# Decoder block: the constant term of the Taylor softmax taken out of the attention matmuls, and the encoder projection row broadcast through DRAM

A Trainium2 kernel in Tile, reviewed for correctness before it was run.

## The reference

~~~python
import numpy as np
import jax
import jax.numpy as jnp
def _softmax(x, axis=-1):
    return jax.nn.softmax(x, axis=axis)
def _gelu(x):
    return jax.nn.gelu(x, approximate=True)
def _silu(x):
    return jax.nn.silu(x)
def _sigmoid(x):
    return jax.nn.sigmoid(x)
def _layernorm(x, axis=-1, eps=1e-05):
    m = jnp.mean(x, axis=axis, keepdims=True)
    v = jnp.var(x, axis=axis, keepdims=True)
    return (x - m) / jnp.sqrt(v + eps)
def _scatter_add(tgt, idx, src, axis=0):
    return tgt.at[idx].add(src)
def _segment_sum(src, seg, n):
    return jax.ops.segment_sum(src, seg, n)
kernel_name = 'mk_decoder_preln_d1_seqx_r4_c02fbc'
def setup_inputs(seed: int=0):
    np.random.seed(seed)
    _w = jnp.asarray
    def _rec_inputs():
        import jax
        import jax.numpy as jnp
        _rk = jax.random.key(seed)
        x = -0.0003929 + 0.9999 * jax.random.normal(jax.random.fold_in(_rk, 1), (16, 256, 256), jnp.float32)
        _lenS = 256 - jax.random.randint(jax.random.fold_in(_rk, 7), (16,), 0, max(1, 256 // 4) + 1, jnp.int32)
        _lenS2 = 256 - jax.random.randint(jax.random.fold_in(_rk, 8), (16,), 0, max(1, 256 // 4) + 1, jnp.int32)
        _ctx_1024P = jax.random.normal(jax.random.fold_in(_rk, 11), (16, 16, 256), jnp.float32)
        _ctx_1024c = jax.random.dirichlet(jax.random.fold_in(_rk, 511), 0.3 * jnp.ones((16,), jnp.float32), (16, 256))
        _ctx_1024t = jnp.einsum('bsk,bkd->bsd', _ctx_1024c, _ctx_1024P)
        _ctx_1024t = _ctx_1024t * jax.lax.rsqrt(jnp.mean(jnp.square(_ctx_1024t)) + 1e-12) * 0.953939
        ctx_1024 = -1.52775e-05 + 0.999936 * (_ctx_1024t + 0.3 * jax.random.normal(jax.random.fold_in(_rk, 611), (16, 256, 256), jnp.float32))
        return (x, ctx_1024)
    x, ctx_1024 = _rec_inputs()
    def _L0_attn_setup():
        import jax, jax.numpy as jnp
        import numpy as np
        DIMS = 256
        HEAD = 16
        HD = DIMS // HEAD
        EPS = 1e-05
        def _freqs_base():
            hd2 = HD // 2
            top = 2595.0 * jnp.log10(jnp.asarray(1.0 + 4000.0 / 200.0, dtype=jnp.float32))
            mel = jnp.power(10.0, jnp.linspace(0.0, top, hd2, dtype=jnp.float32) / 2595.0) - 1.0
            return 200.0 * mel / 1000.0
        def _rope(x, theta):
            T = x.shape[2]
            freqs = theta / 220.0 * _freqs_base()
            ang = jnp.arange(T, dtype=jnp.float32)[:, None] * freqs
            cos, sin = (jnp.cos(ang), jnp.sin(ang))
            xr = x.reshape(*x.shape[:-1], HD // 2, 2)
            a, b = (xr[..., 0], xr[..., 1])
            rot = jnp.stack([a * cos - b * sin, a * sin + b * cos], axis=-1)
            return rot.reshape(x.shape).astype(x.dtype)
        def _taylor_softmax(x):
            t = 1.0 + x + 0.5 * x * x
            return t / jnp.sum(t, axis=-1, keepdims=True)
        key = jax.random.key(seed)
        ks = jax.random.split(key, 4)
        B, T = (1, 512)
        s = 1.0 / np.sqrt(DIMS)
        return {'x': jax.random.normal(ks[0], (B, T, DIMS), dtype=jnp.float32), 'ln_w': jnp.ones((DIMS,), dtype=jnp.float32), 'ln_b': jnp.zeros((DIMS,), dtype=jnp.float32), 'w_q': jax.random.normal(ks[1], (DIMS, DIMS), dtype=jnp.float32) * s, 'w_kv': jax.random.normal(ks[2], (DIMS, 2 * DIMS), dtype=jnp.float32) * s, 'w_o': jax.random.normal(ks[3], (DIMS, DIMS), dtype=jnp.float32) * s, 'theta': jnp.asarray(10000.0, dtype=jnp.float32)}
    _L0_attn_all = _L0_attn_setup()
    _L0_attn_in = {k: v for k, v in _L0_attn_all.items() if k in ('ln_w', 'ln_b', 'w_q', 'w_kv', 'w_o', 'theta')}
    del _L0_attn_all
    def _L0_xattn_setup():
        import jax, jax.numpy as jnp
        import numpy as np
        DIM = 256
        key = jax.random.key(seed)
        k1, k2, k3, k4 = jax.random.split(key, 4)
        decoder_states = jax.random.normal(k1, (32, 128, DIM), dtype=jnp.float32)
        encoder_states = jax.random.normal(k2, (32, 256, DIM), dtype=jnp.float32)
        bound = 1.0 / np.sqrt(2 * DIM)
        mlp_weight = jax.random.uniform(k3, (1, 2 * DIM), minval=-bound, maxval=bound, dtype=jnp.float32)
        mlp_bias = jax.random.uniform(k4, (1,), minval=-bound, maxval=bound, dtype=jnp.float32)
        return {'decoder_states': decoder_states, 'encoder_states': encoder_states, 'step': 0, 'mlp_weight': mlp_weight, 'mlp_bias': mlp_bias}
    _L0_xattn_all = _L0_xattn_setup()
    _L0_xattn_in = {k: v for k, v in _L0_xattn_all.items() if k in ('mlp_weight', 'mlp_bias')}
    del _L0_xattn_all
    def _L0_ffn_setup():
        import jax, jax.numpy as jnp
        import numpy as np
        H = 256
        M = 128
        E = 16
        TOP_K = 2
        SCALE = 2.5
        NORM_TOPK = True
        B, S = (1, 256)
        def _moe(x, gate_w, w_gate, w_up, w_down, ws_gate, ws_up, ws_down):
            T = x.shape[0]
            shared = jax.nn.silu(x @ ws_gate) * (x @ ws_up) @ ws_down
            scores = jax.nn.sigmoid(x.astype(jnp.float32) @ gate_w.T.astype(jnp.float32))
            topk_w, topk_idx = jax.lax.top_k(scores, TOP_K)
            if NORM_TOPK and TOP_K > 1:
                topk_w = topk_w / (topk_w.sum(-1, keepdims=True) + 1e-20)
            topk_w = topk_w * SCALE
            route = jnp.zeros((T, E), topk_w.dtype).at[jnp.arange(T)[:, None], topk_idx].set(topk_w)
            g = jnp.einsum('th,ehm->etm', x, w_gate)
            u = jnp.einsum('th,ehm->etm', x, w_up)
            eo = jnp.einsum('etm,emh->eth', jax.nn.silu(g) * u, w_down)
            routed = jnp.einsum('te,eth->th', route.astype(x.dtype), eo)
            return routed + shared
        key = jax.random.key(seed)
        ks = jax.random.split(key, 8)
        std = 0.02
        return {'hidden_states': jax.random.normal(ks[0], (B, S, H), jnp.float32), 'gate_w': jax.random.normal(ks[1], (E, H), jnp.float32) * std, 'w_gate': jax.random.normal(ks[2], (E, H, M), jnp.float32) * std, 'w_up': jax.random.normal(ks[3], (E, H, M), jnp.float32) * std, 'w_down': jax.random.normal(ks[4], (E, M, H), jnp.float32) * std, 'ws_gate': jax.random.normal(ks[5], (H, M), jnp.float32) * std, 'ws_up': jax.random.normal(ks[6], (H, M), jnp.float32) * std, 'ws_down': jax.random.normal(ks[7], (M, H), jnp.float32) * std}
    _L0_ffn_all = _L0_ffn_setup()
    _L0_ffn_in = {k: v for k, v in _L0_ffn_all.items() if k in ('gate_w', 'w_gate', 'w_up', 'w_down', 'ws_gate', 'ws_up', 'ws_down')}
    del _L0_ffn_all
    return {'x': x, 'ctx_1024': ctx_1024, 'L0_attn_ln_w': _L0_attn_in['ln_w'], 'L0_attn_ln_b': _L0_attn_in['ln_b'], 'L0_attn_w_q': _L0_attn_in['w_q'], 'L0_attn_w_kv': _L0_attn_in['w_kv'], 'L0_attn_w_o': _L0_attn_in['w_o'], 'L0_attn_theta': _L0_attn_in['theta'], 'L0_xattn_mlp_weight': _L0_xattn_in['mlp_weight'], 'L0_xattn_mlp_bias': _L0_xattn_in['mlp_bias'], 'L0_ffn_gate_w': _L0_ffn_in['gate_w'], 'L0_ffn_w_gate': _L0_ffn_in['w_gate'], 'L0_ffn_w_up': _L0_ffn_in['w_up'], 'L0_ffn_w_down': _L0_ffn_in['w_down'], 'L0_ffn_ws_gate': _L0_ffn_in['ws_gate'], 'L0_ffn_ws_up': _L0_ffn_in['ws_up'], 'L0_ffn_ws_down': _L0_ffn_in['ws_down']}
def reference(x, ctx_1024, L0_attn_ln_w, L0_attn_ln_b, L0_attn_w_q, L0_attn_w_kv, L0_attn_w_o, L0_attn_theta, L0_xattn_mlp_weight, L0_xattn_mlp_bias, L0_ffn_gate_w, L0_ffn_w_gate, L0_ffn_w_up, L0_ffn_w_down, L0_ffn_ws_gate, L0_ffn_ws_up, L0_ffn_ws_down):
    import jax
    import jax.numpy as jnp
    def _L0_attn_ref(x, ln_w, ln_b, w_q, w_kv, w_o, theta):
        import jax, jax.numpy as jnp
        import numpy as np
        DIMS = 256
        HEAD = 16
        HD = DIMS // HEAD
        EPS = 1e-05
        def _freqs_base():
            hd2 = HD // 2
            top = 2595.0 * jnp.log10(jnp.asarray(1.0 + 4000.0 / 200.0, dtype=jnp.float32))
            mel = jnp.power(10.0, jnp.linspace(0.0, top, hd2, dtype=jnp.float32) / 2595.0) - 1.0
            return 200.0 * mel / 1000.0
        def _rope(x, theta):
            T = x.shape[2]
            freqs = theta / 220.0 * _freqs_base()
            ang = jnp.arange(T, dtype=jnp.float32)[:, None] * freqs
            cos, sin = (jnp.cos(ang), jnp.sin(ang))
            xr = x.reshape(*x.shape[:-1], HD // 2, 2)
            a, b = (xr[..., 0], xr[..., 1])
            rot = jnp.stack([a * cos - b * sin, a * sin + b * cos], axis=-1)
            return rot.reshape(x.shape).astype(x.dtype)
        def _taylor_softmax(x):
            t = 1.0 + x + 0.5 * x * x
            return t / jnp.sum(t, axis=-1, keepdims=True)
        B, T, _ = x.shape
        mu = jnp.mean(x, axis=-1, keepdims=True)
        var = jnp.mean(jnp.square(x - mu), axis=-1, keepdims=True)
        h = (x - mu) * jax.lax.rsqrt(var + EPS) * ln_w + ln_b
        q = h @ w_q
        kv = h @ w_kv
        k, v = (kv[..., :DIMS], kv[..., DIMS:])
        def to_heads(t):
            return t.reshape(B, T, HEAD, HD).transpose(0, 2, 1, 3)
        q, k, v = (to_heads(q), to_heads(k), to_heads(v))
        scale = HD ** (-0.5)
        q = _rope(q, theta)
        k = _rope(k, theta)
        qk = jnp.einsum('bhkd,bhqd->bhkq', q, k) * scale
        attn = _taylor_softmax(qk)
        wv = jnp.einsum('bhkq,bhqd->bhkd', attn, v)
        wv = wv.transpose(0, 2, 1, 3).reshape(B, T, DIMS)
        return wv @ w_o
    def _L0_xattn_ref(decoder_states, encoder_states, step, mlp_weight, mlp_bias):
        import jax, jax.numpy as jnp
        import numpy as np
        DIM = 256
        w = mlp_weight[0]
        w_enc, w_dec = (w[:DIM], w[DIM:])
        enc_proj = encoder_states @ w_enc
        dec_proj = decoder_states @ w_dec
        attn = dec_proj[:, :, None] + enc_proj[:, None, :] + mlp_bias[0]
        return attn
    def _L0_ffn_ref(hidden_states, gate_w, w_gate, w_up, w_down, ws_gate, ws_up, ws_down):
        import jax, jax.numpy as jnp
        import numpy as np
        H = 256
        M = 128
        E = 16
        TOP_K = 2
        SCALE = 2.5
        NORM_TOPK = True
        B, S = (1, 256)
        def _moe(x, gate_w, w_gate, w_up, w_down, ws_gate, ws_up, ws_down):
            T = x.shape[0]
            shared = jax.nn.silu(x @ ws_gate) * (x @ ws_up) @ ws_down
            scores = jax.nn.sigmoid(x.astype(jnp.float32) @ gate_w.T.astype(jnp.float32))
            topk_w, topk_idx = jax.lax.top_k(scores, TOP_K)
            if NORM_TOPK and TOP_K > 1:
                topk_w = topk_w / (topk_w.sum(-1, keepdims=True) + 1e-20)
            topk_w = topk_w * SCALE
            route = jnp.zeros((T, E), topk_w.dtype).at[jnp.arange(T)[:, None], topk_idx].set(topk_w)
            g = jnp.einsum('th,ehm->etm', x, w_gate)
            u = jnp.einsum('th,ehm->etm', x, w_up)
            eo = jnp.einsum('etm,emh->eth', jax.nn.silu(g) * u, w_down)
            routed = jnp.einsum('te,eth->th', route.astype(x.dtype), eo)
            return routed + shared
        b, s, h = hidden_states.shape
        x = hidden_states.reshape(-1, h)
        out = _moe(x, gate_w, w_gate, w_up, w_down, ws_gate, ws_up, ws_down)
        return out.reshape(b, s, h)
    x = x + _L0_attn_ref(_layernorm(x, axis=-1), L0_attn_ln_w, L0_attn_ln_b, L0_attn_w_q, L0_attn_w_kv, L0_attn_w_o, L0_attn_theta)
    x = x + _L0_xattn_ref(_layernorm(x, axis=-1), ctx_1024, 0, L0_xattn_mlp_weight, L0_xattn_mlp_bias)
    x = x + _L0_ffn_ref(_layernorm(x, axis=-1), L0_ffn_gate_w, L0_ffn_w_gate, L0_ffn_w_up, L0_ffn_w_down, L0_ffn_ws_gate, L0_ffn_ws_up, L0_ffn_ws_down)
    return x
_drawn_inputs = setup_inputs
def setup_inputs(seed=0):
    import zlib
    import numpy as np
    out = dict(_drawn_inputs(seed))
    spreads = {'L0_attn_ln_w': (1.0, 0.6), 'L0_attn_ln_b': (0.0, 0.1)}
    factors = {'L0_ffn_gate_w': 3.358,
     'L0_ffn_w_gate': 3.144,
     'L0_ffn_w_up': 3.116,
     'L0_ffn_w_down': 3.112,
     'L0_ffn_ws_gate': 5.612,
     'L0_ffn_ws_up': 5.49,
     'L0_ffn_ws_down': 5.504}
    for name, (base, spread) in spreads.items():
        noise = np.random.default_rng([zlib.crc32(name.encode()), seed]).standard_normal(out[name].shape)
        drawn = base * np.exp(spread * noise) if base else spread * noise
        out[name] = jnp.asarray(drawn.astype(out[name].dtype))
    for name, factor in factors.items():
        out[name] = (out[name] * factor).astype(out[name].dtype)
    return out
~~~

## The kernel before

This version passed the check below.

~~~python
import math
from contextlib import ExitStack
import numpy as np
import concourse.bass as bass
import concourse.tile as tile
from concourse import mybir
from concourse._compat import with_exitstack
from concourse.bass import ds, ts
from concourse.masks import make_identity
F32 = mybir.dt.float32
AF = mybir.ActivationFunctionType
ALU = mybir.AluOpType
AX = mybir.AxisListType
PSUM = bass.MemoryType.PSUM
P = 128
EPS = 1e-5
HEADS, HD = 16, 16
TOP_SCALE = 2.5
FREQS_BASE = (
    0.0, 0.10897155106067657, 0.2773171067237854, 0.537386953830719,
    0.9391579627990723, 1.5598368644714355, 2.518697738647461, 4.000000953674316,
)
ROUND = 1.5 * 2.0**23
def two_pi_pieces():
    rest, pieces = 2 * math.pi, []
    for bits in (9, 21, 33):
        piece = math.floor(rest * 2.0**bits) / 2.0**bits
        pieces.append(piece)
        rest -= piece
    return pieces + [rest]
@with_exitstack
def decoder_kernel(
    ctx: ExitStack,
    tc: tile.TileContext,
    x: bass.AP,
    ctx_1024: bass.AP,
    ln_w: bass.AP,
    ln_b: bass.AP,
    w_q: bass.AP,
    w_kv: bass.AP,
    w_o: bass.AP,
    theta: bass.AP,
    mlp_weight: bass.AP,
    mlp_bias: bass.AP,
    gate_w: bass.AP,
    w_gate: bass.AP,
    w_up: bass.AP,
    w_down: bass.AP,
    ws_gate: bass.AP,
    ws_up: bass.AP,
    ws_down: bass.AP,
    out: bass.AP,
):
    nc = tc.nc
    B, T, D = x.shape
    E, _, M = w_gate.shape
    KT = D // P
    TT = T // P
    NT = B * TT
    H2 = 2 * HEADS
    GRP = HEADS // 4
    VW = 32
    HALF = HD // 2
    const = ctx.enter_context(tc.tile_pool(name="const", bufs=1))
    xin = ctx.enter_context(tc.tile_pool(name="xin", bufs=3))
    x_all = const.tile([P, NT, D], F32, name="x_all")
    loaded = {}
    def load(b):
        nc.sync.dma_start(out=x_all[:, ts(b, TT)], in_=x[b].rearrange("(t p) d -> p t d", p=P))
        ct = xin.tile([P, TT, D], F32, tag="c", name=f"c_{b}")
        nc.sync.dma_start(out=ct, in_=ctx_1024[b].rearrange("(t p) d -> p t d", p=P))
        loaded[b] = ct
    load(0)
    theta_bc = const.tile([P, 1], F32, name="theta_bc")
    nc.sync.dma_start(out=theta_bc, in_=theta.partition_broadcast(P))
    lnw_sb = const.tile([P, KT], F32, name="lnw_sb")
    lnb_sb = const.tile([P, KT], F32, name="lnb_sb")
    with nc.allow_non_contiguous_dma(reason="a feature to a partition, once"):
        nc.sync.dma_start(out=lnw_sb, in_=ln_w.rearrange("(k p) -> p k", p=P))
        nc.sync.dma_start(out=lnb_sb, in_=ln_b.rearrange("(k p) -> p k", p=P))
    wqkv = const.tile([P, KT, 3 * D], F32, name="wqkv")
    nc.sync.dma_start(out=wqkv[:, :, 0:D], in_=w_q.rearrange("(k p) f -> p k f", p=P))
    nc.sync.dma_start(out=wqkv[:, :, D : 3 * D], in_=w_kv.rearrange("(k p) f -> p k f", p=P))
    mlp_bc = const.tile([P, 2 * D], F32, name="mlp_bc")
    nc.sync.dma_start(out=mlp_bc, in_=mlp_weight[0].partition_broadcast(P))
    bias_bc = const.tile([P, 1], F32, name="bias_bc")
    nc.sync.dma_start(out=bias_bc, in_=mlp_bias.partition_broadcast(P))
    wo_sb = const.tile([P, KT, D], F32, name="wo_sb")
    for k in range(KT):
        half = w_o[ts(k, P)].rearrange("(j two d) f -> two j d f", two=2, d=HD)
        for i in range(2):
            nc.sync.dma_start(out=wo_sb[ts(i, P // 2), k], in_=half[i])
    gate_sb = const.tile([E, D], F32, name="gate_sb")
    nc.sync.dma_start(out=gate_sb, in_=gate_w)
    wg_sb = const.tile([P, E + 1, KT, M], F32, name="wg_sb")
    wu_sb = const.tile([P, E + 1, KT, M], F32, name="wu_sb")
    wd_sb = const.tile([M, E + 1, D], F32, name="wd_sb")
    def load_experts(part, parts):
        n = E // parts
        es = ds(part * n, n)
        for w_sb, w in ((wg_sb, w_gate), (wu_sb, w_up)):
            for e in range(part * n, part * n + n):
                nc.gpsimd.dma_start(out=w_sb[:, e], in_=w[e].rearrange("(k p) m -> p k m", p=P))
        nc.gpsimd.dma_start(out=wd_sb[:, es], in_=w_down[es].rearrange("e m d -> m e d"))
        if part == 0:
            nc.gpsimd.dma_start(out=wg_sb[:, E], in_=ws_gate.rearrange("(k p) m -> p k m", p=P))
            nc.gpsimd.dma_start(out=wu_sb[:, E], in_=ws_up.rearrange("(k p) m -> p k m", p=P))
            nc.gpsimd.dma_start(out=wd_sb[:, E], in_=ws_down)
    ident = const.tile([P, P], F32, name="ident")
    make_identity(nc, ident)
    ones = const.tile([P, T], F32, name="ones")
    nc.vector.memset(ones, 1.0)
    mask = const.tile([P, 2], F32, name="mask")
    for i in range(2):
        nc.vector.tensor_reduce(
            mask[:, i : i + 1], ident.rearrange("p (j two d) -> p two j d", two=2, d=HD)[:, i],
            AX.XY, ALU.add,
        )
    cosf = const.tile([P, TT, HALF, 2], F32, name="cosf")
    sinf = const.tile([P, TT, HALF, 2], F32, name="sinf")
    with tc.tile_pool(name="rope", bufs=1) as rp:
        def col(name):
            return rp.tile([P, 1], F32, name=name)
        q0, big, hi, lo, rem, th = (col(n) for n in ("q0", "big", "hi", "lo", "rem", "th"))
        inv = 1.0 / 220.0
        nc.vector.tensor_scalar(q0, theta_bc, inv, None, ALU.mult)
        nc.vector.tensor_scalar(big, q0, 4097.0, None, ALU.mult)
        nc.vector.tensor_tensor(lo, big, q0, ALU.subtract)
        nc.vector.tensor_tensor(hi, big, lo, ALU.subtract)
        nc.vector.tensor_tensor(lo, q0, hi, ALU.subtract)
        nc.vector.scalar_tensor_tensor(rem, hi, -220.0, theta_bc, ALU.mult, ALU.add)
        nc.vector.scalar_tensor_tensor(rem, lo, -220.0, rem, ALU.mult, ALU.add)
        nc.vector.scalar_tensor_tensor(th, rem, inv, q0, ALU.mult, ALU.add)
        freqs = rp.tile([P, HALF], F32, name="freqs")
        for j, f in enumerate(FREQS_BASE):
            nc.vector.memset(freqs[:, j : j + 1], f)
        nc.vector.tensor_scalar(freqs, freqs, th, None, ALU.mult)
        pos = rp.tile([P, TT], F32, name="pos")
        nc.gpsimd.iota(
            pos, pattern=[[P, TT]], base=0, channel_multiplier=1,
            allow_small_or_imprecise_dtypes=True,
        )
        def angles(name):
            return rp.tile([P, TT, HALF], F32, name=name)
        r, n, nh, c = (angles(k) for k in ("r", "n", "nh", "c"))
        for t in range(TT):
            nc.vector.tensor_scalar(r[:, t], freqs, pos[:, t : t + 1], None, ALU.mult)
        for near in (False, True):
            nc.vector.tensor_scalar(n, r, 1.0 / (2 * math.pi), ROUND, ALU.mult, ALU.add)
            nc.vector.tensor_scalar(n, n, ROUND, None, ALU.subtract)
            if not near:
                nc.vector.tensor_scalar(nh, n, 2.0**-11, ROUND, ALU.mult, ALU.add)
                nc.vector.tensor_scalar(nh, nh, ROUND, 2.0**11, ALU.subtract, ALU.mult)
                nc.vector.tensor_tensor(n, n, nh, ALU.subtract)
            for piece in two_pi_pieces():
                if not near:
                    nc.vector.scalar_tensor_tensor(r, nh, -piece, r, ALU.mult, ALU.add)
                nc.vector.scalar_tensor_tensor(r, n, -piece, r, ALU.mult, ALU.add)
        top = 3.1415925
        nc.vector.tensor_scalar(r, r, top, -top, ALU.min, ALU.max)
        nc.vector.scalar_tensor_tensor(c, r, -1.0, r, ALU.mult, ALU.max)
        nc.vector.tensor_scalar(c, c, -1.0, math.pi / 2, ALU.mult, ALU.add)
        nc.scalar.activation(r, r, AF.Sin)
        nc.scalar.activation(c, c, AF.Sin)
        for i in range(2):
            nc.vector.tensor_scalar(sinf[:, :, :, i], r, 2.0 * i - 1.0, None, ALU.mult)
            nc.vector.tensor_copy(cosf[:, :, :, i], c)
    h3T = const.tile([P, KT, NT * P], F32, name="h3T")
    gateT = const.tile([P, KT, E], F32, name="gateT")
    vaug_bufs = []
    for i in range(2):
        va = const.tile([P, TT, HEADS, VW], F32, name=f"vaug_{i}")
        nc.gpsimd.memset(va, 0.0)
        nc.gpsimd.memset(va[:, :, :, HD : HD + 1], 1.0)
        vaug_bufs.append(va)
    enc = const.tile([P, NT], F32, name="enc")
    neg_half = const.tile([P, TT], F32, name="neg_half")
    nc.vector.memset(neg_half, -0.5)
    with tc.tile_pool(name="work", bufs=2) as work, tc.tile_pool(
        name="small", bufs=4
    ) as small, tc.tile_pool(name="p_sc", bufs=2, space=PSUM) as p_sc, tc.tile_pool(
        name="p_av", bufs=2, space=PSUM
    ) as p_av, tc.tile_pool(name="p_t", bufs=2, space=PSUM) as p_t:
        def stats(src):
            mv = small.tile([P, TT, 2], F32, tag="mv", name="mv")
            for t in range(TT):
                st = small.tile([P, 6], F32, tag="st", name="st")
                nc.vector.bn_stats(st, src[:, t])
                nc.vector.bn_aggr(mv[:, t], st)
            return mv
        def rsqrt_eps(var):
            r = small.tile([P, TT], F32, tag="rs", name="rs")
            nc.gpsimd.tensor_scalar(r, var, 1.0, EPS, ALU.mult, ALU.add)
            nc.gpsimd.tensor_tensor(r, r, neg_half, ALU.pow)
            return r
        def normed(src, mv, r, tag):
            neg = small.tile([P, TT], F32, tag="neg", name="neg")
            nc.gpsimd.tensor_scalar(neg, mv[:, :, 0], -1.0, 1.0, ALU.mult, ALU.mult)
            h = work.tile([P, TT, D], F32, tag=tag, name=tag)
            for t in range(TT):
                nc.gpsimd.tensor_scalar(
                    h[:, t], src[:, t], neg[:, t : t + 1], r[:, t : t + 1], ALU.add, ALU.mult
                )
            return h
        class Sequence:
            def __init__(self, b):
                self.b = b
                self.x = x_all[:, ts(b, TT)]
            def norms(self, step):
                b = self.b
                if step == 0:
                    if b + 1 < B:
                        load(b + 1)
                    if b < 4:
                        load_experts(b, 4)
                    self.mv = stats(self.x)
                elif step == 1:
                    var = self.mv[:, :, 1]
                    r1 = rsqrt_eps(var)
                    v2 = small.tile([P, TT], F32, tag="v2", name="v2")
                    nc.gpsimd.tensor_tensor(v2, r1, r1, ALU.mult)
                    nc.gpsimd.tensor_tensor(v2, v2, var, ALU.mult)
                    r2 = rsqrt_eps(v2)
                    nc.gpsimd.tensor_tensor(r2, r2, r1, ALU.mult)
                    self.h = normed(self.x, self.mv, r2, "h")
                elif step == 2:
                    ct = loaded.pop(b)
                    for t in range(TT):
                        junk = work.tile([P, D], F32, tag="junk", name="junk_c")
                        nc.vector.scalar_tensor_tensor(
                            junk, ct[:, t], 1.0, mlp_bc[:, 0:D], ALU.mult, ALU.mult,
                            accum_out=enc[:, b * TT + t : b * TT + t + 1],
                        )
            def projections(self, step):
                if step == 0:
                    self.hT = work.tile([P, KT, T], F32, tag="hT", name="hT")
                    tp = p_t.tile([P, KT, T], F32, tag="t", name="tp_h")
                    for k in range(KT):
                        for t in range(TT):
                            nc.tensor.transpose(tp[:, k, ts(t, P)], self.h[:, t, ts(k, P)], ident)
                    for k in range(KT):
                        nc.scalar.activation(
                            self.hT[:, k], tp[:, k], AF.Identity,
                            bias=lnb_sb[:, k : k + 1], scale=lnw_sb[:, k : k + 1],
                        )
                    self.qkr = work.tile([P, TT, 2 * D], F32, tag="qkr", name="qkr", bufs=1)
                elif step in (1, 2):
                    self.project_qk(step - 1)
                elif step == 3:
                    self.va = va = vaug_bufs[self.b % 2]
                    pv = p_t.tile([P, TT, D], F32, tag="t", name="pv")
                    for t in range(TT):
                        for k in range(KT):
                            nc.tensor.matmul(
                                pv[:, t], lhsT=self.hT[:, k, ts(t, P)],
                                rhs=wqkv[:, k, 2 * D : 3 * D],
                                start=(k == 0), stop=(k == KT - 1),
                            )
                    for t in range(TT):
                        nc.scalar.copy(
                            va[:, t, :, 0:HD], pv[:, t].rearrange("p (h d) -> p h d", d=HD)
                        )
                elif step == 5:
                    self.qT = work.tile([P, KT, T], F32, tag="qT", name="qT")
                    nc.scalar.copy(self.qT, self.transposed(0))
                elif step == 6:
                    self.kT = kT = work.tile([P, 2, KT, T], F32, tag="kT", name="kT")
                    tp = self.transposed(D)
                    nc.scalar.activation(kT[:, 0], tp, AF.Copy, scale=mask[:, 0:1])
                    nc.vector.tensor_scalar(kT[:, 1], tp, mask[:, 1:2], None, ALU.mult)
            def project_qk(self, t):
                pq = p_t.tile([P, H2, HALF, 2], F32, tag="t", name="pq")
                pq_flat = pq.rearrange("p h i two -> p (h i two)")
                for k in range(KT):
                    nc.tensor.matmul(
                        pq_flat, lhsT=self.hT[:, k, ts(t, P)], rhs=wqkv[:, k, 0 : 2 * D],
                        start=(k == 0), stop=(k == KT - 1),
                    )
                rot = work.tile([P, H2, HD], F32, tag="rot", name="rot")
                m2 = work.tile([P, H2, HALF, 2], F32, tag="m2", name="m2")
                nc.vector.tensor_tensor(
                    rot, pq.rearrange("p h i two -> p h (i two)"),
                    cosf[:, t].rearrange("p i two -> p (i two)").unsqueeze(1)
                    .to_broadcast([P, H2, HD]),
                    ALU.mult,
                )
                nc.vector.tensor_tensor(
                    m2, pq[:, :, :, ::-1],
                    sinf[:, t].unsqueeze(1).to_broadcast([P, H2, HALF, 2]), ALU.mult,
                )
                nc.gpsimd.tensor_tensor(
                    self.qkr[:, t], rot.rearrange("p h d -> p (h d)"),
                    m2.rearrange("p h i two -> p (h i two)"), ALU.add,
                )
            def transposed(self, first):
                tp = p_t.tile([P, KT, T], F32, tag="t", name="tp_qk")
                for k in range(KT):
                    for t in range(TT):
                        nc.tensor.transpose(
                            tp[:, k, ts(t, P)], self.qkr[:, t, ds(first + k * P, P)], ident
                        )
                return tp
            def scores(self, g):
                scs = [p_sc.tile([P, 2, TT, T], F32, tag="sc", name=f"sc_{i}") for i in range(2)]
                for kt in range(TT):
                    for j in range(4):
                        rows = ts(j, 32)
                        nc.tensor.matmul(
                            scs[j // 2][:, j % 2, kt],
                            lhsT=self.kT[rows, g % 2, g // 2, ts(kt, P)],
                            rhs=self.qT[rows, g // 2],
                            start=True, stop=True,
                        )
                self.a = []
                for sc in scs:
                    a = work.tile([P, 2, TT, T], F32, tag="a", name="a", bufs=4)
                    nc.scalar.activation(a, sc, AF.Square, bias=1.0, scale=HD**-0.5)
                    self.a.append(a)
            def products(self, g, a):
                if g == 0:
                    self.xs = work.tile([P, GRP, T], F32, tag="xs", name="xs", bufs=1)
                if g % 2 == 0:
                    self.av = p_av.tile([P, 2, T], F32, tag="av", name="av")
                av = self.av
                for kt in range(TT):
                    for rhs in ("ones", "a"):
                        for j in range(4):
                            head = 8 * (g // 2) + 2 * j + g % 2
                            nc.tensor.matmul(
                                av[ts(j, 32), g % 2], lhsT=self.va[:, kt, head],
                                rhs=ones if rhs == "ones" else a[j // 2][:, j % 2, kt],
                                start=(kt == 0 and rhs == "ones"),
                                stop=(kt == TT - 1 and rhs == "a"),
                            )
                if g == 1:
                    nc.scalar.copy(self.xs[:, 0:2], av)
                elif g == 3:
                    nc.vector.tensor_copy(self.xs[:, 2:4], av)
            def rest(self, step):
                x1 = self.x
                if step in (2, 3):
                    self.normalise(step - 2)
                elif step == 5:
                    self.wvT = work.tile([P, KT, T], F32, tag="hT", name="wvT")
                    tp = p_t.tile([P, KT, T], F32, tag="t", name="tp_wv")
                    for k in range(KT):
                        for q in range(TT):
                            nc.tensor.transpose(
                                tp[:, k, ts(q, P)],
                                self.wv[:, q].rearrange("p h d -> p (h d)")[:, ts(k, P)], ident,
                            )
                    nc.scalar.copy(self.wvT, tp)
                elif step == 6:
                    py = p_t.tile([P, TT, D], F32, tag="t", name="py")
                    for q in range(TT):
                        for k in range(KT):
                            nc.tensor.matmul(
                                py[:, q], lhsT=self.wvT[:, k, ts(q, P)], rhs=wo_sb[:, k],
                                start=(k == 0), stop=(k == KT - 1),
                            )
                    nc.vector.tensor_tensor(x1, py, x1, ALU.add)
                    mv = stats(x1)
                    dec = small.tile([P, TT], F32, tag="dec", name="dec")
                    for t in range(TT):
                        junk = work.tile([P, D], F32, tag="junk", name="junk_d")
                        nc.vector.scalar_tensor_tensor(
                            junk, x1[:, t], mv[:, t, 0:1], mlp_bc[:, D : 2 * D],
                            ALU.subtract, ALU.mult, accum_out=dec[:, t : t + 1],
                        )
                    r = rsqrt_eps(mv[:, :, 1])
                    nc.gpsimd.tensor_tensor(dec, dec, r, ALU.mult)
                    nc.gpsimd.tensor_scalar(dec, dec, bias_bc, 0.0, ALU.add, ALU.add)
                    self.dec = dec
                elif step == 7:
                    pe = p_t.tile([P, T], F32, tag="t", name="pe")
                    for t in range(TT):
                        n = self.b * TT + t
                        nc.tensor.matmul(
                            pe[:, ts(t, P)], lhsT=enc[:, n : n + 1].to_broadcast([P, P]),
                            rhs=ident, start=True, stop=True,
                        )
                    for t in range(TT):
                        nc.vector.scalar_tensor_tensor(
                            x1[:, t], x1[:, t], self.dec[:, t : t + 1], pe, ALU.add, ALU.add
                        )
                    mv = stats(x1)
                    self.h3 = normed(x1, mv, rsqrt_eps(mv[:, :, 1]), "h3")
            def normalise(self, q):
                if q == 0:
                    self.wv = work.tile([P, TT, HEADS, HD], F32, tag="wv", name="wv", bufs=1)
                xt_ps = p_t.tile([P, HEADS, VW], F32, tag="t", name="xt_ps")
                for g in range(GRP):
                    nc.tensor.transpose(
                        xt_ps[:, ts(g, 4)].rearrange("p h d -> p (h d)"),
                        self.xs[:, g, ts(q, P)], ident,
                    )
                rec = small.tile([P, HEADS], F32, tag="rec", name="rec")
                nc.vector.reciprocal(rec, xt_ps[:, :, HD])
                nc.vector.tensor_tensor(
                    self.wv[:, q], xt_ps[:, :, 0:HD],
                    rec.unsqueeze(2).to_broadcast([P, HEADS, HD]), ALU.mult,
                )
            def transpose_h3(self, step):
                if step == 4:
                    tp = p_t.tile([P, KT, T], F32, tag="t", name="tp_h3")
                    for k in range(KT):
                        for t in range(TT):
                            nc.tensor.transpose(tp[:, k, ts(t, P)], self.h3[:, t, ts(k, P)], ident)
                    nc.scalar.copy(h3T[:, :, ts(self.b, T)], tp)
        tpg = p_t.tile([P, KT, E], F32, tag="t", name="tp_g")
        for k in range(KT):
            nc.tensor.transpose(tpg[:, k], gate_sb[:, ts(k, P)], ident[:E, :E])
        nc.vector.tensor_copy(gateT, tpg)
        seqs, pending = {}, None
        for i in range(B + 4):
            if i < B:
                seqs[i] = Sequence(i)
            a, p, c, r, h = (seqs.get(i - lag) for lag in range(5))
            for step in range(8):
                if step % 2 == 0:
                    if c:
                        c.scores(step // 2)
                else:
                    if pending:
                        s, g, squares = pending
                        s.products(g, squares)
                    pending = (c, step // 2, c.a) if c else None
                if r:
                    r.rest(step)
                if p:
                    p.projections(step)
                if h:
                    h.transpose_h3(step)
                if a:
                    a.norms(step)
            seqs.pop(i - 4, None)
    route = const.tile([P, NT, E], F32, name="route")
    with tc.tile_pool(name="router", bufs=1) as rt, tc.tile_pool(
        name="p_r", bufs=1, space=PSUM
    ) as p_r:
        pl = p_r.tile([P, NT, E], F32, name="pl")
        for t in range(NT):
            for k in range(KT):
                nc.tensor.matmul(
                    pl[:, t], lhsT=h3T[:, k, ts(t, P)], rhs=gateT[:, k],
                    start=(k == 0), stop=(k == KT - 1),
                )
        s = rt.tile([P, NT, E], F32, name="s")
        nc.scalar.activation(s, pl, AF.Sigmoid)
        rev = rt.tile([P, E], F32, name="rev")
        nc.gpsimd.iota(
            rev, pattern=[[-1, E]], base=E, channel_multiplier=0,
            allow_small_or_imprecise_dtypes=True,
        )
        def wide(ap):
            return ap.unsqueeze(2).to_broadcast([P, NT, E])
        tops, hots = [], []
        for i in range(2):
            top = rt.tile([P, NT], F32, name=f"top_{i}")
            first = rt.tile([P, NT], F32, name=f"first_{i}")
            hot = rt.tile([P, NT, E], F32, name=f"hot_{i}")
            nc.vector.tensor_reduce(top, s, AX.X, ALU.max)
            nc.vector.tensor_tensor(hot, s, wide(top), ALU.is_equal)
            nc.vector.tensor_tensor(
                hot, hot, rev.unsqueeze(1).to_broadcast([P, NT, E]), ALU.mult
            )
            nc.vector.tensor_reduce(first, hot, AX.X, ALU.max)
            nc.vector.tensor_tensor(hot, hot, wide(first), ALU.is_equal)
            if i == 0:
                nc.vector.scalar_tensor_tensor(s, hot, -4.0, s, ALU.mult, ALU.add)
            tops.append(top)
            hots.append(hot)
        norm = rt.tile([P, NT], F32, name="norm")
        nc.vector.tensor_tensor(norm, tops[0], tops[1], ALU.add)
        nc.vector.tensor_scalar(norm, norm, 1e-20, None, ALU.add)
        nc.vector.reciprocal(norm, norm)
        for top, hot in zip(tops, hots):
            nc.vector.tensor_tensor(top, top, norm, ALU.mult)
            nc.vector.tensor_scalar(top, top, TOP_SCALE, None, ALU.mult)
            nc.vector.tensor_tensor(hot, hot, wide(top), ALU.mult)
        nc.vector.tensor_tensor(route, hots[0], hots[1], ALU.add)
    TB = 4
    out_t = out.rearrange("b (t p) d -> p (b t) d", p=P)
    with tc.tile_pool(name="ew", bufs=3) as ew, tc.tile_pool(
        name="p_gu", bufs=2, space=PSUM
    ) as p_gu, tc.tile_pool(name="p_eo", bufs=4, space=PSUM) as p_eo:
        def hidden(blk, e):
            cols = ts(blk, TB * P)
            pg = p_gu.tile([M, TB * P], F32, tag="g", name="pg")
            pu = p_gu.tile([M, TB * P], F32, tag="u", name="pu")
            for ps, w in ((pg, wg_sb), (pu, wu_sb)):
                for k in range(KT):
                    nc.tensor.matmul(
                        ps, lhsT=w[:, e, k], rhs=h3T[:, k, cols],
                        start=(k == 0), stop=(k == KT - 1),
                    )
            hid = ew.tile([M, TB * P], F32, tag="hid", name="hid")
            nc.scalar.activation(hid, pg, AF.Silu)
            nc.vector.tensor_tensor(hid, hid, pu, ALU.mult)
            return hid
        def add_out(blk, e, hid):
            for half in range(TB // 2):
                eo = p_eo.tile([P, 2, D], F32, tag="eo", name="eo")
                for i in range(2):
                    nc.tensor.matmul(
                        eo[:, i], lhsT=hid[:, ts(2 * half + i, P)], rhs=wd_sb[:, e],
                        start=True, stop=True,
                    )
                t0 = blk * TB + 2 * half
                if e == E:
                    nc.vector.tensor_tensor(x_all[:, ds(t0, 2)], x_all[:, ds(t0, 2)], eo, ALU.add)
                    continue
                for i in range(2):
                    acc = x_all[:, t0 + i]
                    nc.vector.scalar_tensor_tensor(
                        acc, eo[:, i], route[:, t0 + i, e : e + 1], acc, ALU.mult, ALU.add
                    )
        work_list = [(blk, e) for blk in range(NT // TB) for e in (E, *range(E))]
        hid_next = hidden(*work_list[0])
        for i, (blk, e) in enumerate(work_list):
            hid = hid_next
            if i + 1 < len(work_list):
                hid_next = hidden(*work_list[i + 1])
            add_out(blk, e, hid)
            if e == E - 1:
                nc.sync.dma_start(out=out_t[:, ts(blk, TB)], in_=x_all[:, ts(blk, TB)])
_INS = [
    "x", "ctx_1024", "L0_attn_ln_w", "L0_attn_ln_b", "L0_attn_w_q", "L0_attn_w_kv", "L0_attn_w_o",
    "L0_attn_theta", "L0_xattn_mlp_weight", "L0_xattn_mlp_bias", "L0_ffn_gate_w", "L0_ffn_w_gate",
    "L0_ffn_w_up", "L0_ffn_w_down", "L0_ffn_ws_gate", "L0_ffn_ws_up", "L0_ffn_ws_down",
]
def kernel(**inputs):
    import concourse.bacc as bacc
    from concourse.bass_utils import run_bass_kernel_spmd
    nc = bacc.Bacc("TRN2", target_bir_lowering=False, num_devices=1)
    arrays, args = {}, []
    for name in _INS:
        a = np.ascontiguousarray(inputs[name])
        if a.ndim == 0:
            a = a.reshape(1)
        arrays[f"in_{name}_dram"] = a
        args.append(
            nc.dram_tensor(
                f"in_{name}_dram", a.shape, mybir.dt.from_np(a.dtype), kind="ExternalInput"
            ).ap()
        )
    shape = inputs["x"].shape
    args.append(nc.dram_tensor("out_dram", shape, F32, kind="ExternalOutput").ap())
    with tile.TileContext(nc) as tc:
        decoder_kernel(tc, *args)
    r = run_bass_kernel_spmd(nc, [arrays], core_ids=[0])
    return r.results[0]["out_dram"]
~~~

## The change

The Taylor softmax numerator is proportional to (1 + x)² + 1, and the "+1" part contributes only the sum of the values and the token count T. The change drops the matmuls against `ones`, takes the token sum of the layer-normed input as an `accum_out` of the activation that already evacuates it, multiplies that by the value weights once per sequence, and adds the result and T when the heads are normalised. It also replaces the two broadcasting matmuls of the encoder projection with a small store to a DRAM scratch tensor and a partition-broadcast load three iterations later. Both remove TensorE work from the loop.

~~~diff
--- before.py
+++ after.py
@@ -107,10 +107,8 @@
             nc.gpsimd.dma_start(out=wu_sb[:, E], in_=ws_up.rearrange("(k p) m -> p k m", p=P))
             nc.gpsimd.dma_start(out=wd_sb[:, E], in_=ws_down)
     ident = const.tile([P, P], F32, name="ident")
     make_identity(nc, ident)
-    ones = const.tile([P, T], F32, name="ones")
-    nc.vector.memset(ones, 1.0)
     mask = const.tile([P, 2], F32, name="mask")
     for i in range(2):
         nc.vector.tensor_reduce(
             mask[:, i : i + 1], ident.rearrange("p (j two d) -> p two j d", two=2, d=HD)[:, i],
@@ -172,8 +170,9 @@
         va = const.tile([P, TT, HEADS, VW], F32, name=f"vaug_{i}")
         nc.gpsimd.memset(va, 0.0)
         nc.gpsimd.memset(va[:, :, :, HD : HD + 1], 1.0)
         vaug_bufs.append(va)
+    enc_rows = nc.dram_tensor("enc_rows", [B, T], F32, kind="Internal").ap()
     enc = const.tile([P, NT], F32, name="enc")
     neg_half = const.tile([P, TT], F32, name="neg_half")
     nc.vector.memset(neg_half, -0.5)
     with tc.tile_pool(name="work", bufs=2) as work, tc.tile_pool(
@@ -230,19 +229,26 @@
                         nc.vector.scalar_tensor_tensor(
                             junk, ct[:, t], 1.0, mlp_bc[:, 0:D], ALU.mult, ALU.mult,
                             accum_out=enc[:, b * TT + t : b * TT + t + 1],
                         )
+                elif step == 4:
+                    with nc.allow_non_contiguous_dma(reason="a word to a token"):
+                        nc.sync.dma_start(
+                            out=enc_rows[b].rearrange("(t p) -> p t", p=P), in_=enc[:, ts(b, TT)]
+                        )
             def projections(self, step):
                 if step == 0:
                     self.hT = work.tile([P, KT, T], F32, tag="hT", name="hT")
                     tp = p_t.tile([P, KT, T], F32, tag="t", name="tp_h")
                     for k in range(KT):
                         for t in range(TT):
                             nc.tensor.transpose(tp[:, k, ts(t, P)], self.h[:, t, ts(k, P)], ident)
+                    self.hsum = small.tile([P, KT], F32, tag="hsum", name="hsum")
                     for k in range(KT):
                         nc.scalar.activation(
                             self.hT[:, k], tp[:, k], AF.Identity,
                             bias=lnb_sb[:, k : k + 1], scale=lnw_sb[:, k : k + 1],
+                            accum_out=self.hsum[:, k : k + 1],
                         )
                     self.qkr = work.tile([P, TT, 2 * D], F32, tag="qkr", name="qkr", bufs=1)
                 elif step in (1, 2):
                     self.project_qk(step - 1)
@@ -259,8 +265,19 @@
                     for t in range(TT):
                         nc.scalar.copy(
                             va[:, t, :, 0:HD], pv[:, t].rearrange("p (h d) -> p h d", d=HD)
                         )
+                elif step == 4:
+                    ps = p_t.tile([P, HEADS, HD], F32, tag="t", name="ps_vsum")
+                    for k in range(KT):
+                        nc.tensor.matmul(
+                            ps.rearrange("p h d -> p (h d)"),
+                            lhsT=self.hsum[:, k : k + 1].to_broadcast([P, P]),
+                            rhs=wqkv[:, k, 2 * D : 3 * D],
+                            start=(k == 0), stop=(k == KT - 1),
+                        )
+                    self.vsum = work.tile([P, HEADS, HD], F32, tag="vsum", name="vsum", bufs=2)
+                    nc.scalar.copy(self.vsum, ps)
                 elif step == 5:
                     self.qT = work.tile([P, KT, T], F32, tag="qT", name="qT")
                     nc.scalar.copy(self.qT, self.transposed(0))
                 elif step == 6:
@@ -322,23 +339,26 @@
                 if g % 2 == 0:
                     self.av = p_av.tile([P, 2, T], F32, tag="av", name="av")
                 av = self.av
                 for kt in range(TT):
-                    for rhs in ("ones", "a"):
-                        for j in range(4):
-                            head = 8 * (g // 2) + 2 * j + g % 2
-                            nc.tensor.matmul(
-                                av[ts(j, 32), g % 2], lhsT=self.va[:, kt, head],
-                                rhs=ones if rhs == "ones" else a[j // 2][:, j % 2, kt],
-                                start=(kt == 0 and rhs == "ones"),
-                                stop=(kt == TT - 1 and rhs == "a"),
-                            )
+                    for j in range(4):
+                        head = 8 * (g // 2) + 2 * j + g % 2
+                        nc.tensor.matmul(
+                            av[ts(j, 32), g % 2], lhsT=self.va[:, kt, head],
+                            rhs=a[j // 2][:, j % 2, kt],
+                            start=(kt == 0), stop=(kt == TT - 1),
+                        )
                 if g == 1:
                     nc.scalar.copy(self.xs[:, 0:2], av)
                 elif g == 3:
                     nc.vector.tensor_copy(self.xs[:, 2:4], av)
             def rest(self, step):
                 x1 = self.x
+                if step == 0:
+                    self.enc_row = work.tile([P, T], F32, tag="enc_row", name="enc_row")
+                    nc.sync.dma_start(
+                        out=self.enc_row, in_=enc_rows[self.b].partition_broadcast(P)
+                    )
                 if step in (2, 3):
                     self.normalise(step - 2)
                 elif step == 5:
                     self.wvT = work.tile([P, KT, T], F32, tag="hT", name="wvT")
@@ -371,15 +391,9 @@
                     nc.gpsimd.tensor_tensor(dec, dec, r, ALU.mult)
                     nc.gpsimd.tensor_scalar(dec, dec, bias_bc, 0.0, ALU.add, ALU.add)
                     self.dec = dec
                 elif step == 7:
-                    pe = p_t.tile([P, T], F32, tag="t", name="pe")
-                    for t in range(TT):
-                        n = self.b * TT + t
-                        nc.tensor.matmul(
-                            pe[:, ts(t, P)], lhsT=enc[:, n : n + 1].to_broadcast([P, P]),
-                            rhs=ident, start=True, stop=True,
-                        )
+                    pe = self.enc_row
                     for t in range(TT):
                         nc.vector.scalar_tensor_tensor(
                             x1[:, t], x1[:, t], self.dec[:, t : t + 1], pe, ALU.add, ALU.add
                         )
@@ -394,11 +408,15 @@
                         xt_ps[:, ts(g, 4)].rearrange("p h d -> p (h d)"),
                         self.xs[:, g, ts(q, P)], ident,
                     )
                 rec = small.tile([P, HEADS], F32, tag="rec", name="rec")
-                nc.vector.reciprocal(rec, xt_ps[:, :, HD])
+                nc.vector.tensor_scalar(rec, xt_ps[:, :, HD], float(T), None, ALU.add)
+                nc.vector.reciprocal(rec, rec)
                 nc.vector.tensor_tensor(
-                    self.wv[:, q], xt_ps[:, :, 0:HD],
+                    self.wv[:, q], xt_ps[:, :, 0:HD], self.vsum, ALU.add
+                )
+                nc.vector.tensor_tensor(
+                    self.wv[:, q], self.wv[:, q],
                     rec.unsqueeze(2).to_broadcast([P, HEADS, HD]), ALU.mult,
                 )
             def transpose_h3(self, step):
                 if step == 4:
~~~

## The check

The check is the build for the chip, then a run in the instruction-level simulator with its race detector on. The run must end, and the outputs must be finite and agree with the reference within bounds. The ways it can end:

A. it passes
B. a data race: two accesses to the same memory (SBUF, PSUM or DRAM) that nothing orders, a PSUM bank conflict among them
C. a semaphore race: a wait that different increments can meet, or an increment or clear that is not ordered with a wait and can change what the wait sees
D. deadlock or hang: instructions wait on each other for ever, whether the build finds the cycle, the simulator stops, or the run times out
E. NaN or inf turns up in an output or on the way
F. wrong values: finite, but they differ from the reference by more than the check allows
G. a read of memory that was never written or still holds another tile's data, or an access out of bounds
H. the build refuses the kernel: no space, an operand or instruction that the hardware rules do not allow, or a check of the builder such as low-precision accumulation
I. the chip stops the program with an error

## The review, before the run

**Least trusted: the head order of `vsum`.** The attention output is not held in natural head order. `products` puts `head = 8 * (g // 2) + 2 * j + g % 2` on rows `ts(j, 32)` of group g. `normalise` transposes `self.xs[:, g, ...]` into `xt_ps[:, ts(g, 4)]`, so slot 4g + j holds that head. `wo_sb` is loaded through `"(j two d) f -> two j d f"` to match this slot order.

`vsum` comes from `rhs=wqkv[:, k, 2 * D : 3 * D]`, and those columns are loaded from `w_kv` unpermuted. Its index is therefore the natural head. The add `xt_ps[:, :, 0:HD], self.vsum` then pairs slot s with head s.

In each block of eight, slots 0 to 7 hold heads 0, 2, 4, 6, 1, 3, 5, 7. Only slots 0 and 7 agree, so 12 of 16 heads receive another head's value sum. Nothing downstream undoes this.

Size of the error: with `ln_b` spread 0.1 and rms `ln_w` near 1.4, a `vsum` entry is about 30 to 35. The denominator is 256 plus a sum of squares near 1300. The error in `wv` is about 1.41·34/1590 ≈ 0.03, and it stays near that after `w_o`. That is far above fp32 noise. It also perturbs the router logits and should flip the top-2 choice for some of the 4096 tokens, which changes those rows by tenths.

**DRAM scratch.** `enc_rows` is a plain `nc.dram_tensor`, not a pool tile. The store is in `norms(4)`, and the load is in `rest(0)` three iterations later. Both are issued from `nc.sync`, which alone does not order them (Trainium skill, "DMA: Bandwidth & Descriptors"). A semaphore wait exists only if the framework tracks this tensor by overlap. If it does not, the race detector fires before values are compared. No line of the kernel settles this.

**SBUF space.** With 32-byte padding, the constants including the later `route` take about 140,480 B, `xin` 6,144, `work` 65,536 and `small` 1,152. The total is about 213,300 B against roughly 212,992 (208 KiB). Without `route` alive at that time it is about 211,260. The two new work tags add 4 KiB and removing `ones` gives back 1 KiB. This is tight, and depends on how the pool regions are laid out.

**Checked and found safe**
- Algebra: the denominator is `xt_ps[:, :, HD]` plus `float(T)`, and the value column of ones is still in `va`. The split itself is right apart from the ordering.
- `hsum`: it sums the activation's output, so bias and scale are included. The broadcast `lhsT` puts the same row on all 128 partitions.
- PSUM flags: within a quadrant the kt = 0 matmul has `start`, kt = 1 follows, and group g finishes before g + 1 starts in the same bank.
- PSUM space: 4 + 2 + 2 banks, unchanged. `ps_vsum` needs 1 KiB of a `t` slot.
- `vsum`, two slots: sequence b + 2 writes at step 4 of the iteration in which b was read at steps 2 and 3, so there is no slot cycle.
- `enc_row`, two slots: the slot needed was last read at step 7 two iterations earlier.
- `hT` shares its tag with `wvT`. Step 4 reads `hsum`, not `hT`, so lifetimes are unchanged.
- `enc` column order: `"(t p) -> p t"` matches `b * TT + t`, and the row is read back in token order.
- VectorE operands: each new instruction has at most one PSUM input.
- NaN: the denominator is at least 256, and every new tile is written before it is read.

A 0.02, B 0.16, C 0.01, D 0.01, E 0.01, F 0.68, G 0.01, H 0.09, I 0.01

Forecast: F

## The result

The version was refused by the build.

~~~text
ValueError: Not enough space for pool "small" with 1.125 kb per partition, max_allocated=0 in MemoryType.SB. There was 0.65625 kb per partition left
  Pool allocated at kernel.py:178
  line 568, in kernel: decoder_kernel(tc, *args)
~~~

## The repair

A later version passed the same check. Against the failing version:

~~~diff
--- before.py
+++ after.py
@@ -62,7 +62,7 @@
     VW = 32
     HALF = HD // 2
     const = ctx.enter_context(tc.tile_pool(name="const", bufs=1))
-    xin = ctx.enter_context(tc.tile_pool(name="xin", bufs=3))
+    xin = ctx.enter_context(tc.tile_pool(name="xin", bufs=2))
     x_all = const.tile([P, NT, D], F32, name="x_all")
     loaded = {}
     def load(b):
@@ -276,7 +276,11 @@
                             start=(k == 0), stop=(k == KT - 1),
                         )
                     self.vsum = work.tile([P, HEADS, HD], F32, tag="vsum", name="vsum", bufs=2)
-                    nc.scalar.copy(self.vsum, ps)
+                    for i in range(2):
+                        nc.scalar.copy(
+                            self.vsum[:, ts(i, 8)].rearrange("p (two j) d -> p two j d", two=2),
+                            ps[:, ts(i, 8)].rearrange("p (j two) d -> p two j d", two=2),
+                        )
                 elif step == 5:
                     self.qT = work.tile([P, KT, T], F32, tag="qT", name="qT")
                     nc.scalar.copy(self.qT, self.transposed(0))
~~~

## Which parts matter

Each of these was run through the same check:

- only the part of the repair at lines 65 to 65 (from `xin = ctx.enter_context(tc.tile_pool(name="xin", bufs=3))`) of the failing version: gave wrong values ("output 0 (16, 256, 256): relative error 6.338e-02 (under 2e-2 is asked for); farthest at (3, 202, 36): -6.559372901916504 for -3.09145450592041")
- only the part of the repair at lines 279 to 279 (from `nc.scalar.copy(self.vsum, ps)`) of the failing version: was refused by the build, as before

## Why

**The fault.** The SBUF budget is overdrawn per partition. The refused pool is `small`, opened in the same `with` as `work`, but it is only the last request to meet the shortage.

`small` has `bufs=4`. Padded to 32 bytes, its tags are `mv`, `st`, `rs`, `neg`, `v2`, `dec` and the new `hsum` at 32 B each, and `rec` at 64 B. That is 288 B times 4 = 1,152 B, the message's "1.125 kb". The message leaves 0.65625 kb = 672 B, so 480 B are missing.

The change moves the balance as follows:

- `enc_row` in `work` (`bufs=2`): 2 × 1,024 = 2,048 B more.
- `vsum` with `bufs=2`: 2 × 1,024 = 2,048 B more.
- `hsum` in `small`: 4 × 32 = 128 B more.
- `ones` removed from `const`: 1,024 B less.

The net growth is 3,200 B. Working back from the message, the version before had 2,720 B to spare, and 2,720 − 3,200 = −480.

**Where the space goes.** `const` with `route` takes 140,480 B, `xin` 6,144 B and `work` 65,536 B, together 212,160 B. With the 672 B left over, that makes 212,832 B, which is 160 B under 208 KiB. If `route` were not counted, the sum would fall 2,208 B short of 208 KiB. The message therefore fits much better with `route`, a tile of the `bufs=1` pool `const`, being counted while `work` and `small` are placed, although the code writes it only later. What holds the remaining 160 B is not shown.

**The repair.** `xin` going from `bufs=3` to `bufs=2` gives back one slot of `c`, `[P, TT, D]` in fp32, 2,048 B. That covers the 480 B and leaves 1,568 B. It is a cure, since the request itself shrinks.

Two slots are enough. `load(b + 1)` is issued in `norms(0)` of sequence b, while `c_b` is read in `norms(2)`. At most two tiles are held, and `load(b + 2)` comes after the last read of `c_b`.

The run of the line-65 part alone decides this: the kernel built, and failed later on values. The line-279 part alone "was refused by the build, as before", so those lines have nothing to do with the refusal.

**A second fault behind the first.** The line-279 part cures wrong values. `ps` holds the value sums in natural head order, while `xt_ps` holds heads 0, 2, 4, 6, 1, 3, 5, 7 within each block of eight. The two strided copies put head 8i + 2j + two in slot 8i + 4·two + j. Without them, the relative error is 6.338e-02 where "under 2e-2 is asked for". Both parts are needed to pass.

**Not settled.** The evidence does not show which step of the build sizes the pools, or what "max_allocated=0" stands for. Moving `route` out of `const` into a pool opened after `work` closes should also free 2,048 B (not run).

## On a chip

Nothing was built, so this version never reaches a chip. The limit rests on a real one: the Trainium skill's page "SBUF — State Buffer" gives about 208 KiB usable per partition on trn2, after 16 KiB kept for DMA descriptors. By the code's sizes, the pools open during the main loop come to 211,264 B without `route`, so it is this pool layout that does not fit; no run shows harm on silicon.

## The review in hindsight

The review did the decisive sum and then discounted it. It wrote "The total is about 213,300 B against roughly 212,992 (208 KiB)", which is already over the limit, and its 1,152 B for `small` is exactly the message's figure. The step that went wrong is "Without `route` alive at that time it is about 211,260". It let that smaller figure stand beside the larger one and gave H only 0.09.

That sentence assumes `const` might not yet contain `route`. The code says `route = const.tile(...)`, and `const` has `bufs=1` and stays open in the `ExitStack` for the whole kernel. Unless pools grow after later ones have been placed, its region has to include `route` before `work` and `small` can sit behind it. The version before fits under either reading, so its pass could not excuse the overflow.

The review's main argument, the head order of `vsum`, was sound. The run with only the `xin` line changed gave wrong values. It was the second failure, though, and the question was about the first: the build refuses before any value is computed. So the review named the cause but chose another letter.

The doubt about `enc_rows` did not come true. The later version keeps that store and load unchanged and passed with the race detector on.

## What to carry to other kernels

When a change adds tiles to a nearly full kernel, multiply each new tag's padded size by its own `bufs` or, where it sets none, its pool's, subtract what was removed, and compare with the space left. Count every tile of a long-lived `bufs=1` pool, including those written late in the code. The pool named in the message may only be the last to ask: here the growth was mostly in `work` and the cure in `xin`. A build refusal can hide a value fault, so recheck index orders after the space is fixed.
